# A change to a kernel

A Trainium2 kernel in raw Bass. Each change is traced through the code before it is run; then its result is given, and at the end why.

## The inputs

From the reference program:

~~~python
kernel_name = 'mk_recurrent_d1_jaxref_r4_2a51d3'
~~~

The reference program's inputs, by name, type and shape:

~~~text
L0_attn_x: float32 [8, 512, 512]
L0_attn_Wq: float32 [512, 256]
L0_attn_Wk: float32 [512, 256]
L0_attn_Wkg1: float32 [512, 16]
L0_attn_Wkg2: float32 [16, 256]
L0_attn_bkg2: float32 [256]
L0_attn_Wv: float32 [512, 512]
L0_attn_Wg: float32 [512, 512]
L0_attn_bg: float32 [512]
L0_attn_Wo: float32 [512, 512]
L0_attn_ln1_w: float32 [512]
L0_attn_ln2_w: float32 [512]
L0_attn_W1: float32 [512, 1408]
L0_attn_W3: float32 [512, 1408]
L0_attn_W2: float32 [1408, 512]
L0_ffn_U: float32 [8, 512, 64]
L0_ffn_V: float32 [8, 64, 512]
L0_ffn_W1: float32 [512, 512]
L0_ffn_b1: float32 [512]
L0_ffn_W2: float32 [512, 8]
L0_ffn_b2: float32 [8]
~~~

## The kernel

This version passes the check below. Parts that the changes do not touch are left out, as marked.

~~~python
from contextlib import ExitStack
import concourse.bass as bass
from concourse import mybir
F32 = mybir.dt.float32
F32R = mybir.dt.float32r
ALU = mybir.AluOpType
ACT = mybir.ActivationFunctionType
AX = mybir.AxisListType.X
EXP_LN_SET = "natural_log_exp_and_others"
SILU_SET = "silu_and_others"
P = 128
EPS = 1e-5
GATE_SCALE = 1.0 / 16.0
class Counts:
    def __init__(self, nc, ctx, prefix):
        self.nc, self.ctx, self.prefix, self.sems, self.per = nc, ctx, prefix, {}, {}
    def add(self, name, per=1, ctx=None):
# ... lines 18 to 20 left out
    def sem(self, name):
        return self.sems[name]
    def at(self, name, i, k=None):
        per = self.per[name]
        return self.sems[name], i * per + (per + (per if k is None else k))
# ... lines 26 to 28 left out
    def credits(self, eng):
        for name, sem in self.sems.items():
            eng.sem_inc(sem, self.per[name])
class Regions:
    def __init__(self, counts, name, regions, order, early=()):
        self.counts, self.name, self.regions = counts, name, regions
        self.where, used = {}, [0] * len(regions)
        for n, result in enumerate(order):
            r = n % len(regions)
            used[r] += 1
            self.where[result] = (r, used[r], 1 if early and result not in early else 0)
        for r, n in enumerate(used):
            counts.add(f"{name}{r}_ready", n)
            counts.add(f"{name}{r}_taken", n)
    def region(self, result):
        return self.regions[self.where[result][0]]
    def ready_sem(self, result):
        return self.counts.sem(f"{self.name}{self.where[result][0]}_ready")
    def taken_sem(self, result):
        return self.counts.sem(f"{self.name}{self.where[result][0]}_taken")
    def value(self, what, result, i, less, before):
        r, k, bodies = self.where[result]
        name = f"{self.name}{r}_{what}"
        return self.counts.at(name, i, k - less + (bodies - before) * self.counts.per[name])
    def free(self, result, i):
        return self.value("taken", result, i, 1, 0)
    def ready(self, result, i):
        return self.value("ready", result, i, 0, 0)
    def ready_before(self, result, i):
        return self.value("ready", result, i, 0, 1)
    def taken(self, result, i):
        return self.value("taken", result, i, 0, 0)
    def taken_before(self, result, i):
        return self.value("taken", result, i, 0, 1)
def pass_over(pe, ring, results, i):
    for result in results:
        pe.wait_ge(*ring.free(result, i))
        pe.sem_inc(ring.ready_sem(result), 1)
        pe.sem_inc(ring.taken_sem(result), 1)
def bcast(ap, axis, n):
    shape = list(ap.shape)
    shape.insert(axis, n)
    return ap.unsqueeze(axis).broadcast_to(shape)
def product3(pe, out, terms, first=True, last=True):
    end = len(terms) - 1
    for n, ((lh, ll), (rh, rl)) in enumerate(terms):
        pe.matmul(out, lh, rh, start=first and n == 0, stop=False)
        pe.matmul(out, lh, rl, start=False, stop=False)
        ins = pe.matmul(out, ll, rh, start=False, stop=last and n == end)
    return ins
def loop(eng, n, first, body, peel=False):
    loop_parts(eng, n, {None: first}, lambda i, ahead: body(i, lambda: ahead(None)), peel)
def loop_parts(eng, n, parts, body, peel=False, before=None, skip=None, first=True):
    for part, work in parts.items() if first else ():
# ... lines 83 to 85 left out
    if before:
        before("body")
    if peel:
        body(0, lambda part: parts[part](1))
    with eng.Fori(1 if peel else 0, n - 1) as i:
        body(i, lambda part: parts[part](i + 1))
    body(n - 1, skip or (lambda part: None))
def nothing(i):
    pass
def row(dram, i):
    return dram[bass.ds(i, 1)]
def make_constants(nc, consts, D):
# ... lines 98 to 104 stand in the diff
            def step(ins):
                nonlocal n
                n += 1
                ins.then_inc(s_fill, 1)
                pool.wait_ge(s_fill, n)
            def select(ap, op, base, pattern, cm, fill):
                step(pool.affine_select(out=ap, in_=ap, compare_op=op, fill=fill, base=base,
                                        pattern=pattern, channel_multiplier=cm))
            step(pool.memset(ident, 0.0))
            select(ident, ALU.not_equal, 0, [[-1, P]], 1, 1.0)
# ... lines 115 to 120 stand in the diff
            a = avg32.rearrange("p (a b) -> p a b", b=32)
            select(a, ALU.is_ge, 0, [[-32, 4], [0, 32]], 1, 0.0)
            select(a, ALU.is_ge, 31, [[32, 4], [0, 32]], -1, 0.0)
            step(pool.memset(avg_all, 1.0 / D))
            step(pool.memset(eps, EPS))
            step(pool.memset(ones, 1.0))
def flat(ap):
    return ap.rearrange("p a b -> p (a b)")
def attention_weights(nc, ctx, KT, D, KD, RANK):
    def sb(name, shape, dt=F32):
        return ctx.enter_context(nc.sbuf_tensor("a_" + name, shape, dt))[:]
    w = {name: [sb(name + part, [P, KT, n], F32R) for part in ("hi", "lo")]
         for name, n in (("wkg1", RANK), ("wk", KD), ("wq", KD), ("wv", D), ("wg", D), ("wo", D))}
    w["wkg2"] = sb("wkg2", [P, KD], F32R)
    for name, shape in (("bkg2", [P, KD // P]), ("bg", [P, KT]), ("ln1", [P, KT]),
                        ("stage", [P, 2, D]), ("fold", [P, D // 32, 16]), ("mean", [P, D // 32])):
        w[name] = sb(name, shape)
    return w
def prepare_attention_weights(nc, ctx, pool, w, Wq, Wk, Wkg1, Wkg2, bkg2, Wv, Wg, bg, Wo, ln1_w):
    s_small, s_step = (ctx.enter_context(nc.semaphore(f"aw_{n}")) for n in ("small", "step"))
    s_load = [ctx.enter_context(nc.semaphore(f"aw_load{n}")) for n in range(2)]
    steps = [0]
    def step(ins):
        steps[0] += 1
        ins.then_inc(s_step, 1)
        pool.wait_ge(s_step, steps[0])
# ... lines 147 to 150 left out
    for dst, src in ((w["bkg2"], bkg2), (w["bg"], bg), (w["ln1"], ln1_w)):
        pool.dma_start(dst, src.rearrange("(m p) -> p m", p=P), allow_slow_non_contiguous=True).then_inc(s_small, 16)
    sources = {"wkg1": Wkg1, "wk": Wk, "wq": Wq, "wv": Wv, "wg": Wg, "wo": Wo}
    jobs = [(name, src, kt) for name, src in sources.items() for kt in range(src.shape[0] // P)]
    def load(n):
        _, src, kt = jobs[n]
        pool.dma_start(w["stage"][:, n % 2, 0:src.shape[1]], src[kt * P:(kt + 1) * P, :]).then_inc(s_load[n % 2], 16)
    load(0)
    pool.wait_ge(s_small, 64)
    for at in (0, 32):
        step(pool.tensor_copy(w["wkg2"][at:at + RANK, :], small))
    step(pool.tensor_tensor(w["wkg2"][64:64 + RANK, :], small, w["wkg2"][0:RANK, :].bitcast(F32), ALU.subtract))
    for n, (name, src, kt) in enumerate(jobs):
# ... lines 164 to 181 left out
def phase_f(nc, outer, background, consts, shared, x, U, V, W1, b1, W2, b2, xn_d, r1_d, gate_d):
    ident, eps = consts[0], consts[-1]
    NB, T, D = x.shape
    KT, TT = D // P, T // P
    E, R = U.shape[0], U.shape[2]
    ctx = ExitStack()
    with ctx:
        def sb(name, shape, dt=F32):
            return ctx.enter_context(nc.sbuf_tensor("f_" + name, shape, dt))[:]
# ... lines 191 to 209 left out
        s_w1, s_v, s_u, s_small, s_turned, s_whi, s_wlo, s_next = (
            ctx.enter_context(nc.semaphore(f"fw_{n}")) for n in ("w1", "v", "u", "small", "turned", "hi", "lo", "next"))
        w1_pieces = [(w1_in[:, k, :], w1[0][:, k, :], w1[1][:, k, :]) for k in range(KT)]
        vu_pieces = [(turned[m], w[0][:, m, :], w[1][:, m, :]) for w in (vt, ut) for m in range(KT)]
        count = Counts(nc, ctx, "f")
# ... lines 215 to 221 left out
        dense = Regions(count, "dense", psum[3:8], ["logit"] + vs + hs + us, hs)
        LAST = KT - 1
# ... lines 224 to 228 left out
        def _(sp):
# ... lines 230 to 233 left out
            def weights(_):
                sp.dma_start(w1_in, W1.rearrange("(k p) n -> p k n", p=P)).then_inc(s_w1, 16)
                sp.dma_start(b1_sb, b1.rearrange("(kt p) -> p kt", p=P),
                             allow_slow_non_contiguous=True).then_inc(s_small, 16)
                sp.dma_start(w2, W2.rearrange("(kt p) e -> p kt e", p=P)).then_inc(s_small, 16)
                sp.dma_start(b2_sb, b2.partition_broadcast(P)).then_inc(s_small, 16)
                sp.dma_start(v_in, V.rearrange("(m a) r d -> (a r) m d", a=P // R)).then_inc(s_v, 16)
                for m in range(KT):
                    sp.dma_start(u_in[:, m, :].rearrange("p (k r) -> p k r", r=R),
                                 U[:, m * P:(m + 1) * P, :].rearrange("k p r -> p k r")).then_inc(s_u, 16)
# ... lines 244 to 250 left out
            def body(i, ahead):
# ... lines 252 to 260 left out
        def _(dve):
# ... lines 262 to 294 left out
            def body(i, ahead):
# ... lines 296 to 324 left out
        def _(act):
# ... lines 326 to 355 left out
            def body(i, ahead):
# ... lines 357 to 374 left out
        def _(pe):
            def turn_weights(_):
                pe.wait_ge(*turn.taken(f"xn{LAST}", 0))
                for w, (s_in, need, src) in enumerate(((s_v, 16, v_in), (s_u, 16 * KT, u_in))):
                    pe.wait_ge(s_in, need)
                    for m in range(KT):
                        if w > 0:
                            pe.wait_ge(s_wlo, KT + m + 1)
                        for k in range(KT):
                            ins = pe.transpose(turned[m][:, k * P:(k + 1) * P], src[:, k, m * P:(m + 1) * P], ident)
                        ins.then_inc(s_turned, 1)
                pe.wait_ge(s_wlo, KT + len(vu_pieces))
            def turn_row(i):
                pe.wait_ge(*count.at("norm", i))
                for m in range(KT):
                    pe.wait_ge(*turn.free(f"xn{m}", i))
                    ps = turn.region(f"xn{m}")
                    for t in range(TT):
                        ins = pe.transpose(ps[:, t * P:(t + 1) * P], xt[:, t, m * P:(m + 1) * P], ident)
                    ins.then_inc(turn.ready_sem(f"xn{m}"), 1)
            def linear(i, name, w, src, blocks, split=None):
                for m in blocks:
                    pe.wait_ge(*dense.free(f"{name}{m}", i))
                ps = [dense.region(f"{name}{m}") for m in blocks]
                for k in range(KT):
                    if split:
                        pe.wait_ge(*count.at(split, i, k + 1))
                    for n, m in enumerate(blocks):
                        ins = product3(pe, ps[n], [(tuple(a[:, k, m * P:(m + 1) * P] for a in w),
                                                    tuple(a[:, k, :] for a in src))], first=k == 0, last=k == LAST)
                        if k == LAST:
                            ins.then_inc(dense.ready_sem(f"{name}{m}"), 1)
# ... lines 407 to 410 left out
            def body(i, ahead):
                pe.wait_ge(*dense.taken(f"h{LAST}", i))
                pe.wait_ge(*dense.free("logit", i))
                ps = dense.region("logit")
                for m in range(KT):
                    for t in range(2 * m, min(2 * m + 2, TT)):
                        for k in range(KT):
                            ins = pe.matmul(ps[:, t * E:(t + 1) * E], h1[:, k, t * P:(t + 1) * P], w2[:, k, :],
                                            start=k == 0, stop=k == LAST)
                        if t == TT - 1:
                            ins.then_inc(dense.ready_sem("logit"), 1)
# ... lines 422 to 425 left out
                for m in range(KT):
                    pe.wait_ge(*turn.free(f"alpha{m}", i))
                    ps = turn.region(f"alpha{m}")
                    for t in range(TT):
                        ins = pe.transpose(ps[:, t * P:(t + 1) * P], alpha[:, t, m * P:(m + 1) * P], ident)
                    ins.then_inc(turn.ready_sem(f"alpha{m}"), 1)
# ... lines 432 to 436 left out
            def before(part):
                if part == "h":
                    pe.wait_ge(s_wlo, KT)
                    pass_over(pe, turn, alphas, -1)
                if part in ("h", "body"):
                    pass_over(pe, dense, {"h": ["logit"] + vs, "body": us}[part], -1)
            def skip(part):
                slots, results = {"xn": (turn, xn_parts), "h": (dense, hs)}[part]
                pass_over(pe, slots, results, NB)
# ... lines 446 to 452 stand in the diff
    GR = KD // P
    NC = T // P
    KH, VH = 16, 32
    HG = P // KH
    QD = D // P
    HQ = P // VH
    H64, H32 = P // 2, P // 4
    ctx = ExitStack()
    with ctx:
        def sb(name, shape, dt=F32):
            return ctx.enter_context(nc.sbuf_tensor("a_" + name, shape, dt))[:]
        def pair(name, shape):
            return [sb(name + part, shape, F32R) for part in ("hi", "lo")]
        wkg1, wq, wk, wv, wg, wo = (w[name] for name in ("wkg1", "wq", "wk", "wv", "wg", "wo"))
        RANK = wkg1[0].shape[2]
# ... lines 468 to 470 left out
        r1 = sb("r1", [P, T])
        u = sb("u", [P, T], F32R)
        shape = [P, GR * NC, P]
        k_sb, q_sb = flat(w["stage"]).rearrange("p (c t) -> p c t", t=P), sb("q", shape)
        neg, soft, cum = sb("neg", shape), sb("soft", shape), sb("cum", shape)
        lv64, lv32, dq, dk = sb("lv64", shape), sb("lv32", shape), sb("dq", shape), sb("dk", shape)
# ... lines 477 to 499 stand in the diff
        zs, values = [f"z{g}" for g in range(GR)], [f"v{c}" for c in range(NC)]
        gates, outs = [f"g{m}" for m in range(KT)], [f"o{m}" for m in range(KT)]
        assert GR == 2 and NC == 4
        order = [(None, ["kt0"]), ("k0", ["k0"]), (None, ["ds0", "kt1"]), ("k1", ["k1"]),
                 (None, ["ds1", "var0", "kt2"]), ("q0", ["q0"]), ("q1", ["q1"]), (None, ["ds2", "var1"]),
                 ("u", ["u"]), (None, ["var2"]), ("z", zs), ("v0", values[:1]),
                 (None, ["var3"]), ("v1", values[1:]), ("g", gates),
                 (None, outs), ("body", [])]
# ... lines 508 to 514 stand in the diff
        block = ctx.enter_context(nc.Block())
        def tokens(c):
            return slice(c * P, (c + 1) * P)
        @block.sync
        def _(sp):
# ... lines 520 to 526 left out
            def body(i, ahead):
# ... lines 528 to 533 left out
            sp.sem_inc(count.sem("xa_in"), 16)
            load_r1(0)
            loop_parts(sp, NB, {"xa": load}, body, skip=next_phase, first=False)
            sp.wait_ge(s_next, 16)
        @block.vector
        def _(dve):
            def split(i):
                for m in range(KT):
# ... lines 542 to 551 stand in the diff
                dve.tensor_copy(u[0:RANK], ps).then_inc(count.sem("uhi"), 1)
                dve.tensor_copy(u[64:64 + RANK], ps).then_inc(count.sem("uhi"), 1)
                dve.wait_ge(*count.at("uhi", i))
                dve.tensor_tensor(u[32:32 + RANK], ps, u[0:RANK].bitcast(F32), ALU.subtract).then_inc(dense.taken_sem("u"), 1)
            def sum_gates(i):
                def group(buf, g):
                    return flat(buf[:, g * NC:(g + 1) * NC, :])
                for g in range(GR):
                    dve.wait_ge(*count.at("absz", i, g + 1))
                    dve.wait_ge(*dense.ready(f"z{g}", i))
                    dve.tensor_scalar(group(neg, g), dense.region(f"z{g}"),
                                                          bkg2_sb[:, g:g + 1], 0.0, ALU.add, ALU.min).then_inc(dense.taken_sem(f"z{g}"), 1)
                for g in range(GR):
                    dve.wait_ge(*dense.taken(f"z{g}", i))
# ... lines 566 to 568 left out
                    for gc in range(g * NC, (g + 1) * NC):
                        dve.tensor_tensor_scan(cum[:, gc, :], ones, neg[:, gc, :], 0.0, ALU.mult,
                                                            ALU.add).then_inc(count.sem("cum"), 1)
                dve.wait_ge(*count.at("cum", i))
                for dst, n, ref in ((lv64, P, H64 - 1), (lv32, H64, H32 - 1), (dq, H32, H32 // 2 - 1)):
                    cv = flat(cum).rearrange("p (b t) -> p b t", t=n)
                    dv = flat(dst).rearrange("p (b t) -> p b t", t=n)
                    at = cv[:, :, ref]
# ... lines 577 to 622 stand in the diff
                                dve.scalar_tensor_tensor(new[:, g, :], old[:, g, :],
                                                                        decay[:, gc:gc + 1], new[:, g, :],
                                                                        ALU.mult, ALU.add).then_inc(count.sem("state"), 1)
                            dve.wait_ge(*count.at("state", i, GR * c))
                    else:
                        ahead("u")
                    if c > 0:
                        gated(i, c - 1)
                ahead("gates")
# ... lines 632 to 638 stand in the diff
                    dve.tensor_tensor(xn[:, m, :], dense.region(f"o{m}"), xn[:, m, :],
                                                          ALU.add).then_inc(dense.taken_sem(f"o{m}"), 1)
            def gated(i, c):
                dve.wait_ge(*count.at("rn", i, c + 1))
                dve.tensor_tensor(rn, rn, oc, ALU.mult).then_inc(count.sem("og"), 1)
                dve.wait_ge(*dense.taken(f"g{LAST}", i))
                dve.wait_ge(*count.at("og", i, 2 * c + 1))
                dve.tensor_tensor(rn, rn, gsilu[:, :, tokens(c)], ALU.mult).then_inc(count.sem("og"), 1)
                dve.wait_ge(*count.at("og", i, 2 * c + 2))
                dve.tensor_copy(og_hl[0][:, :, tokens(c)], rn).then_inc(count.sem("oghi"), 1)
                dve.wait_ge(*count.at("oghi", i, c + 1))
# ... lines 650 to 665 stand in the diff
                    pool.tensor_tensor(xa[:, m, :], xa[:, m, :], r1, ALU.mult).then_inc(count.sem("xa"), 1)
# ... lines 667 to 686 stand in the diff
            def half(buf, n, part):
                return flat(buf).rearrange("p (b a t) -> p b a t", a=2, t=n // 2)[:, :, part, :]
            def split(i):
                act.wait_ge(*dense.ready_before(f"g{LAST}", i))
# ... lines 691 to 693 left out
            def fill(name, buf, g, scale):
                def part(i):
                    act.wait_ge(*dense.ready(f"{name}{g}", i))
                    act.activation(flat(buf[:, g * NC:(g + 1) * NC, :]),
                                                            dense.region(f"{name}{g}"), ACT.Copy, scale=scale).then_inc(dense.taken_sem(f"{name}{g}"), 1)
                return part
            def soft_gates(i):
                def group(g):
                    return flat(soft[:, g * NC:(g + 1) * NC, :])
                for g in range(GR):
                    act.wait_ge(*dense.ready(f"z{g}", i))
# ... lines 705 to 711 left out
            def value(i, c):
                act.wait_ge(*dense.ready(f"v{c}", i))
                act.activation(v_tok[:, c, :], dense.region(f"v{c}"), ACT.Copy).then_inc(dense.taken_sem(f"v{c}"), 1)
            def exponentials(i):
# ... lines 716 to 723 left out
                act.activation(dk, dq, ACT.Exp, scale=-GATE_SCALE).then_inc(count.sem("edk"), 1)
                act.wait_ge(*count.at("edk", i))
                act.activation(dq, dq, ACT.Exp, scale=GATE_SCALE).then_inc(count.sem("edq"), 1)
# ... lines 727 to 730 left out
                act.activation(qhat, cum, ACT.Exp, scale=GATE_SCALE).then_inc(count.sem("eqh"), 1)
                act.activation(decay, cum[:, :, P - 1], ACT.Exp, scale=GATE_SCALE).then_inc(count.sem("decay"), 1)
            def output_gate(i):
# ... lines 734 to 737 left out
                for m in range(KT):
                    act.wait_ge(*dense.ready(f"g{m}", i))
                    act.activation(gsilu[:, m, :], dense.region(f"g{m}"), ACT.Silu,
                                                       bias=bg_sb[:, m:m + 1]).then_inc(dense.taken_sem(f"g{m}"), 1)
                act.preload_act_table_set(EXP_LN_SET)
            def body(i, ahead):
                ahead("split")
                for c in range(NC):
                    if c + 1 < NC:
                        act.wait_ge(*dense.ready(f"kt{c}", i))
                        act.activation(flat(kt_sb), dense.region(f"kt{c}")[:, 0:GR * P],
                                                            ACT.Copy).then_inc(dense.taken_sem(f"kt{c}"), 1)
# ... lines 750 to 753 left out
                    act.wait_ge(*mix.ready(c, i))
                    ps = mix.region(c)
                    act.activation(flat(sq), ps, ACT.Square).then_inc(count.sem("sq"), 1)
                    if c > 0:
                        act.wait_ge(*count.at("og", i, 2 * (c - 1) + 1))
                    act.activation(flat(oc), ps, ACT.Copy).then_inc(mix.taken_sem(c), 1)
# ... lines 760 to 764 left out
                act.wait_ge(*dense.taken(f"o{LAST}", i))
                act.dma_start(row(xmid_d, i).rearrange("o p m t -> p (o m) t"), xn).then_inc(count.sem("xmid_out"), 16)
            def inverse_deviation(i, c):
                act.wait_ge(*dense.ready(f"var{c}", i))
# ... lines 769 to 771 left out
                act.activation(flat(rn), ps, ACT.Ln, bias=eps).then_inc(dense.taken_sem(f"var{c}"), 1)
                act.wait_ge(*dense.taken(f"var{c}", i))
                act.activation(rn, rn, ACT.Exp, scale=-0.5).then_inc(count.sem("rn"), 1)
            parts = {"split": split}
            for name, buf, scale in (("k", k_sb, VH ** -0.5), ("q", q_sb, 1.0)):
                for g in range(GR):
                    parts[f"{name}{g}"] = fill(name, buf, g, scale)
            parts.update({"z": soft_gates, "v0": lambda i: value(i, 0), "exponentials": exponentials, "g": output_gate})
            act.preload_act_table_set(EXP_LN_SET)
            loop_parts(act, NB, parts, body)
        @block.tensor
        def _(pe):
            def linear(i, name, w, src, m):
                pe.wait_ge(*dense.free(f"{name}{m}", i))
# ... lines 786 to 810 stand in the diff
                ps = dense.region(f"var{c}")
                pe.matmul(ps, avg32, flat(sq), start=True, stop=True).then_inc(dense.ready_sem(f"var{c}"), 1)
            def keys(i):
                pe.wait_ge(*dense.free("k0", i))
                ps = dense.region("k0")
                for k in range(KT):
                    pe.wait_ge(*count.at("xalo", i, k + 1))
                    ins = product3(pe, ps, [(tuple(a[:, k, 0:P] for a in wk), tuple(a[:, k, :] for a in xa_hl))],
                                   first=k == 0, last=k == LAST)
                ins.then_inc(dense.ready_sem("k0"), 1)
            def inner_gate(i):
                pe.wait_ge(*dense.free("u", i))
                ps = dense.region("u")
                product3(pe, ps[0:RANK], [
                    (tuple(a[:, k, :] for a in wkg1), tuple(a[:, k, :] for a in xa_hl)) for k in range(KT)]).then_inc(dense.ready_sem("u"), 1)
            def key_gates(i):
                pe.wait_ge(*dense.taken("u", i))
                for g in range(GR):
                    pe.wait_ge(*dense.free(f"z{g}", i))
                    ps = dense.region(f"z{g}")
                    pe.matmul(ps, wkg2[:, g * P:(g + 1) * P], u, start=True, stop=True).then_inc(dense.ready_sem(f"z{g}"), 1)
            def value_rows(i, chunks):
                for c in chunks:
                    pe.wait_ge(*dense.free(f"v{c}", i))
                    ps = dense.region(f"v{c}")
                    product3(pe, ps, [
                        (tuple(a[:, k, tokens(c)] for a in xa_hl), tuple(a[:, k, :] for a in wv)) for k in range(KT)]).then_inc(dense.ready_sem(f"v{c}"), 1)
            def output_gates(i):
# ... lines 839 to 846 stand in the diff
                        pe.wait_ge(*count.at("mkh", i))
                        pe.wait_ge(*dense.free(f"kt{c}", i))
                        ps = dense.region(f"kt{c}")
                        for g in range(GR):
                            ins = pe.transpose(ps[:, g * P:(g + 1) * P], khat[:, gcs[g], :], ident)
# ... lines 852 to 866 stand in the diff
                    if c > 0:
# ... lines 868 to 891 stand in the diff
                variance(i, NC - 1)
                ahead("v1")
                ahead("g")
                pe.wait_ge(*count.at("oglo", i))
                for m in range(KT):
                    linear(i, "o", wo, og_hl, m)
            parts = {"k0": keys, "k1": lambda i: linear(i, "k", wk, xa_hl, 1),
                     "q0": lambda i: linear(i, "q", wq, xa_hl, 0), "q1": lambda i: linear(i, "q", wq, xa_hl, 1),
                     "u": inner_gate, "z": key_gates, "v0": lambda i: value_rows(i, range(1)),
                     "v1": lambda i: value_rows(i, range(1, NC)), "g": output_gates}
            loop_parts(pe, NB, parts, body, before=lambda part: pass_over(pe, dense, late.get(part, []), -1),
# ... lines 903 to 909 stand in the diff
    TT = T // P
    AHEAD = 2
    STAGES = 4
    ctx = ExitStack()
    with ctx:
        def sb(name, shape, dt=F32):
            return ctx.enter_context(nc.sbuf_tensor("m_" + name, shape, dt))[:]
        def pair(name, shape):
            return [sb(name + part, shape, F32R) for part in ("hi", "lo")]
# ... lines 919 to 930 left out
        count = Counts(nc, ctx, "m")
# ... lines 932 to 939 left out
        dense = Regions(count, "dense", psum[1:4], late + early + turned, early)
# ... lines 941 to 948 left out
        s_ln2 = ctx.enter_context(nc.semaphore("m_ln2"))
        s_load = [ctx.enter_context(nc.semaphore(f"m_wload{n}")) for n in range(STAGES)]
        s_scaled, s_whi, s_wlo = (ctx.enter_context(nc.semaphore(f"m_w{n}")) for n in ("scaled", "hi", "lo"))
# ... lines 952 to 955 left out
        def _(sp):
# ... lines 957 to 961 left out
            def weights(first, end):
                for n in range(first, end):
                    src = jobs[n][0]
                    if n >= STAGES:
                        sp.wait_ge(s_wlo, n - STAGES + 1)
                    sp.dma_start(stage[n % STAGES], src).then_inc(s_load[n % STAGES], 16)
            def body(i, ahead):
# ... lines 969 to 986 left out
        def _(dve):
            def weights(j):
                if j >= FT:
                    return
                for n in range(3 * j, 3 * j + 3):
                    _, scale, hi, lo = jobs[n]
                    if scale is not None:
                        dve.wait_ge(s_load[n % STAGES], 16 * (n // STAGES + 1))
                        dve.tensor_tensor(stage[n % STAGES], stage[n % STAGES], bcast(scale, 2, P),
                                          ALU.mult).then_inc(s_scaled, 1)
                for n in range(3 * j, 3 * j + 3):
                    _, scale, hi, lo = jobs[n]
                    dve.wait_ge(s_whi, n + 1)
                    dve.tensor_tensor(lo, stage[n % STAGES], hi.bitcast(F32), ALU.subtract).then_inc(s_wlo, 1)
# ... lines 1001 to 1023 left out
            def body(i, ahead):
                first = isinstance(i, int) and i == 0
# ... lines 1026 to 1056 left out
        def _(act):
            def weights(j):
                if j >= FT:
                    return
                for n in range(3 * j, 3 * j + 3):
                    _, scale, hi, _ = jobs[n]
                    if scale is not None:
                        act.wait_ge(s_scaled, scaled_so_far(n))
                    else:
                        act.wait_ge(s_load[n % STAGES], 16 * (n // STAGES + 1))
                    act.activation(hi, stage[n % STAGES], ACT.Copy).then_inc(s_whi, 1)
# ... lines 1068 to 1101 left out
            def body(i, ahead):
                first = isinstance(i, int) and i == 0
# ... lines 1104 to 1133 left out
        def _(pe):
            def mean_square(i):
# ... lines 1136 to 1138 left out
                pe.matmul(ps, avg_all, sq_sum, start=True, stop=True).then_inc(mean.ready_sem("ms"), 1)
            def up(i, j):
                for n, (ab, w) in enumerate((("a", w1), ("b", w3))):
                    pe.wait_ge(s_wlo, 3 * j + n + 1)
                    pe.wait_ge(*dense.free(f"{ab}{j}", i))
                    ps = dense.region(f"{ab}{j}")
                    for k in range(KT):
# ... lines 1146 to 1151 left out
                        ins = pe.matmul(ps, wl, xh, start=False, stop=k == KT - 1)
                    ins.then_inc(dense.ready_sem(f"{ab}{j}"), 1)
            def down(i, j):
# ... lines 1155 to 1157 left out
                for m in range(KT):
                    if j == 0:
                        pe.wait_ge(*acc.free(m, i))
# ... lines 1161 to 1165 left out
                    ins = pe.matmul(ps, ll, rh, start=False, stop=j == FT - 1)
                    if j == FT - 1:
                        ins.then_inc(acc.ready_sem(m), 1)
                if j < FT - 1:
                    ins.then_inc(count.sem("w2"), 1)
# ... lines 1171 to 1173 left out
            def body(i, ahead):
# ... lines 1175 to 1183 left out
                for t in range(TT):
                    pe.wait_ge(*dense.free(f"t{t}", i))
                    ps = dense.region(f"t{t}")
                    for m in range(KT):
                        ins = pe.transpose(ps[:, m * P:(m + 1) * P], gate[:, m, t * P:(t + 1) * P], ident)
                    ins.then_inc(dense.ready_sem(f"t{t}"), 1)
# ... lines 1190 to 1195 left out
            loop_parts(pe, NB, {"ms": mean_square, "up": first_up}, body, before=before, skip=skip)
# ... lines 1197 to 1199 left out
def build(nc, x, Wq, Wk, Wkg1, Wkg2, bkg2, Wv, Wg, bg, Wo, ln1_w, ln2_w, W1, W3, W2, U, V, fW1, fb1, fW2, fb2, out):
    NB, T, D = x.shape
    KT = D // P
    scratch = [nc.dram_tensor(f"scratch_{n}", (NB, P, KT, T), F32, kind="Internal").ap()
               for n in ("xn", "gate", "xmid")]
    xn_d, gate_d, xmid_d = scratch
# ... lines 1206 to 1212 stand in the diff
        with ExitStack() as actx:
            aw = attention_weights(nc, actx, KT, D, Wk.shape[1], Wkg1.shape[1])
            def background(sems, pool):
                prepare_attention_weights(nc, sems, pool, aw, Wq, Wk, Wkg1, Wkg2, bkg2, Wv, Wg, bg, Wo, ln1_w)
            gate_stored = phase_f(nc, ctx, background, consts, shared, x, U, V, fW1, fb1, fW2, fb2, xn_d, r1_d, gate_d)
            xmid_stored = phase_a(nc, ctx, consts, gate_stored, shared, aw, xn_d, r1_d, xmid_d)
        phase_m(nc, consts, xmid_stored, shared, x, xmid_d, gate_d, W1, W3, W2, ln2_w, out)
def kernel(**inputs):
# ... lines 1221 to 1229 left out
    shape = inputs["L0_attn_x"].shape
# ... lines 1231 to 1234 left out
~~~

## The check

Each version is built for the chip and then run in the instruction-level simulator with its race detector on. The run must end, and the outputs must be finite and agree with the reference within bounds. A version can fail by a data race, a semaphore race, a deadlock, NaN or inf, wrong values, a read of memory that it has not written, or a refusal by the build. The simulator fills memory that was never written with NaN and refuses most reads of bytes that still belong to an earlier tile.

## Change 1, to the kernel above

~~~diff
--- before.py
+++ after.py
@@ -98,7 +98,7 @@
     with ExitStack() as ctx:
         s_fill = ctx.enter_context(nc.semaphore("s_fill"))
         block = ctx.enter_context(nc.Block())
-        ident, hmask, causal, avg32, avg_all, ones, eps = consts
+        ident, hmask, parity, causal, avg32, avg_all, ones, eps = consts
         @block.gpsimd
         def _(pool):
             n = 0
@@ -115,6 +115,9 @@
             step(pool.memset(hmask, 1.0))
             select(hmask, ALU.is_ge, 0, [[-16, 8]], 1, 0.0)
             select(hmask, ALU.is_ge, 15, [[16, 8]], -1, 0.0)
+            step(pool.tensor_copy(parity, hmask[:, 0:2]))
+            for h in range(2, 8, 2):
+                step(pool.tensor_tensor(parity, parity, hmask[:, h:h + 2], ALU.add))
             step(pool.memset(causal, 1.0))
             select(causal, ALU.is_ge, 0, [[1, P]], -1, 0.0)
             step(pool.memset(avg32, 1.0 / 32))
@@ -446,7 +449,7 @@
             loop_parts(pe, NB, parts, body, before=before, skip=skip)
         return count.at("gate_out", NB - 1)
 def phase_a(nc, outer, consts, gate_stored, shared, w, xn_d, r1_d, xmid_d):
-    ident, hmask, causal, avg32, _, ones, eps = consts
+    ident, hmask, parity, causal, avg32, _, ones, eps = consts
     NB, _, KT, T = xn_d.shape
     D = KT * P
     KD = w["wkg2"].shape[1]
@@ -477,23 +480,23 @@
         khat, qhat = soft, neg
         decay = sb("decay", [P, GR * NC])
         v_tok = sb("v_tok", [P, NC, D])
-        qx64 = [sb(f"qx64_{g}", [P, HG, H64]) for g in range(GR)]
-        qx32 = [sb(f"qx32_{g}", [P, 2, HG, H32]) for g in range(GR)]
-        qxd = [sb(f"qxd_{g}", [P, 4, HG, H32]) for g in range(GR)]
-        a_sb = [sb(f"a{g}", [P, 2, HG, H64]) for g in range(GR)]
+        qx64 = sb("qx64", [P, GR * NC, 2, H64])
+        qx32 = sb("qx32", [P, GR * NC * 2, 2, H32])
+        qxd = sb("qxd", [P, GR * NC * 4, 2, H32])
+        a_sb = [sb(f"a{n}", [P, 2, GR, 2, P]) for n in range(2)]
         kt_sb = flat(w["fold"]).rearrange("p (g t) -> p g t", g=GR)
         state = [sb(f"state{n}", [P, GR, HG * VH]) for n in range(2)]
         sq, oc, rn = sb("sq", [P, QD, P]), sb("oc", [P, QD, P]), sb("rn", [P, QD, P])
         og_hl = pair("og", [P, KT, T])
         psum = [ctx.enter_context(nc.psum_tensor(f"a_ps{b}", [P, 512], F32))[:] for b in range(4)]
-        ps_att = [ctx.enter_context(nc.psum_tensor(f"a_att{g}", [P, 2, HG, H64], F32))[:] for g in range(2)]
+        ps_att = [ctx.enter_context(nc.psum_tensor(f"a_att{n}", [P, 2, GR, 2, P], F32))[:] for n in range(2)]
         count = Counts(nc, ctx, "a")
         for name, per in (("xa_in", 32), ("xn_in", 16), ("xa", KT), ("xahi", KT), ("xalo", KT), ("uhi", 2),
                           ("absz", GR),
                           ("expz", GR), ("softz", GR), ("logg", GR), ("cum", GR * NC), ("offs", 3),
                           ("offk", 1), ("e64", 2), ("e32", 2), ("edk", 1), ("edq", 1), ("ekh", 1), ("eqh", 1),
-                          ("decay", 1), ("m64", 2), ("m32", 2), ("mdk", 1), ("mdq", 1), ("mkh", 1), ("mqh", 1),
-                          ("qxs", 2 * GR * NC), ("qxd", GR * NC), ("state", GR * (NC - 2)),
+                          ("decay", 1), ("m64", 3), ("m32", 3), ("mdk", 1), ("mdq", 2), ("mkh", 1), ("mqh", 1),
+                          ("state", GR * (NC - 2)), ("first", NC - 1), ("weighing", NC),
                           ("sq", NC), ("rn", NC), ("og", 2 * NC), ("oghi", NC), ("oglo", NC)):
             count.add(name, per)
         count.add("xmid_out", 16, outer)
@@ -508,7 +511,7 @@
         early = {part: results for part, results in order if part}
         late = {order[n + 1][0]: results for n, (part, results) in enumerate(order) if not part}
         dense = Regions(count, "dense", psum[0:3], sum((results for _, results in order), []), sum(early.values(), []))
-        att = Regions(count, "att", ps_att, [f"{c}_{g}" for c in range(NC) for g in range(GR)])
+        att = Regions(count, "att", ps_att, [f"{c}_{n}" for c in range(NC) for n in range(2)])
         mix = Regions(count, "mix", psum[3:4], list(range(NC)))
         LAST = KT - 1
         s_next = ctx.enter_context(nc.semaphore("a_next"))
@@ -542,10 +545,6 @@
                     dve.wait_ge(*count.at("xahi", i, m + 1))
                     dve.tensor_tensor(xa_hl[1][:, m, :], xa[:, m, :],
                                                     xa_hl[0][:, m, :].bitcast(F32), ALU.subtract).then_inc(count.sem("xalo"), 1)
-            def spread_d(i, c, g):
-                gc = g * NC + c
-                q = dq[:, gc, :].rearrange("p (b t) -> p b t", t=H32)
-                dve.tensor_tensor(qxd[g], bcast(q, 2, HG), bcast(bcast(hmask, 1, 4), 3, H32), ALU.mult).then_inc(count.sem("qxd"), 1)
             def inner_gate(i):
                 dve.wait_ge(*dense.ready("u", i))
                 ps = dense.region("u")[0:RANK]
@@ -577,46 +576,54 @@
                     dve.tensor_tensor(dv, cv, bcast(at, 2, n), ALU.subtract).then_inc(count.sem("offs"), 1)
             def weigh_upper(i):
                 dve.wait_ge(*dense.taken(f"q{GR - 1}", i))
-                for name, buf, n in (("64", lv64, P), ("32", lv32, H64)):
-                    for part, src in ((0, k_sb), (1, q_sb)):
-                        b = flat(buf).rearrange("p (b a t) -> p b a t", a=2, t=n // 2)[:, :, part, :]
-                        s = flat(src).rearrange("p (b a t) -> p b a t", a=2, t=n // 2)[:, :, part, :]
-                        dve.wait_ge(*count.at("e" + name, i, part + 1))
-                        dve.tensor_tensor(b, b, s, ALU.mult).then_inc(count.sem("m" + name), 1)
+                for name, buf, n, spread in (("64", lv64, P, qx64), ("32", lv32, H64, qx32)):
+                    def halves(ap, part):
+                        return flat(ap).rearrange("p (b a t) -> p b a t", a=2, t=n // 2)[:, :, part, :]
+                    dve.wait_ge(*count.at("e" + name, i, 1))
+                    dve.tensor_tensor(halves(buf, 0), halves(buf, 0), halves(k_sb, 0),
+                                      ALU.mult).then_inc(count.sem("m" + name), 1)
+                    dve.wait_ge(*count.at("e" + name, i, 2))
+                    for odd in range(2):
+                        dve.scalar_tensor_tensor(spread[:, :, odd, :], halves(buf, 1), parity[:, odd:odd + 1],
+                                                 halves(q_sb, 1), ALU.mult, ALU.mult).then_inc(count.sem("m" + name), 1)
             def weigh_last(i):
                 dve.wait_ge(*count.at("edk", i))
                 dve.tensor_tensor(dk, dk, k_sb, ALU.mult).then_inc(count.sem("mdk"), 1)
                 dve.wait_ge(*count.at("edq", i))
-                dve.tensor_tensor(dq, dq, q_sb, ALU.mult).then_inc(count.sem("mdq"), 1)
-            def first_spread(i):
-                dve.wait_ge(*count.at("mdq", i))
-                for g in range(GR):
-                    spread_d(i, 0, g)
+                def blocks(ap):
+                    return flat(ap).rearrange("p (b t) -> p b t", t=H32)
+                for odd in range(2):
+                    dve.scalar_tensor_tensor(qxd[:, :, odd, :], blocks(dq), parity[:, odd:odd + 1], blocks(q_sb),
+                                             ALU.mult, ALU.mult).then_inc(count.sem("mdq"), 1)
             def clear(_):
                 dve.memset(u.bitcast(F32), 0.0)
                 for ps in ps_att:
-                    for half in range(2):
-                        dve.memset(ps[:, half], 0.0)
+                    for strip in range(2):
+                        dve.memset(ps[:, strip], 0.0)
             def body(i, ahead):
                 ahead("split")
                 for c in range(NC):
                     if c > 0:
                         dve.wait_ge(*mix.ready(c - 1, i))
-                    for g in range(GR):
-                        dve.wait_ge(*att.ready(f"{c}_{g}", i))
-                        ps = att.region(f"{c}_{g}")
-                        cz = causal.rearrange("p (a t) -> p a t", a=2)
-                        dve.tensor_tensor(a_sb[g], ps, bcast(cz, 2, HG), ALU.mult).then_inc(att.taken_sem(f"{c}_{g}"), 1)
-                        if c + 1 < NC:
-                            spread_d(i, c + 1, g)
+                    for n in range(2):
+                        dve.wait_ge(*att.ready(f"{c}_{n}", i))
+                        ps = att.region(f"{c}_{n}").rearrange("p s g o t -> p (s g o) t")
+                        dve.tensor_tensor(a_sb[n].rearrange("p s g o t -> p (s g o) t"), ps, bcast(causal, 1, 4 * GR),
+                                          ALU.mult).then_inc(att.taken_sem(f"{c}_{n}"), 1)
                     if c + 1 < NC:
                         new, old = state[(c + 1) % 2], state[c % 2]
                         dve.wait_ge(*dense.ready(f"ds{c}", i))
-                        ds = dense.region(f"ds{c}").rearrange("p (g h v) -> p g h v", g=GR, v=VH)
-                        dve.tensor_tensor(new.rearrange("p g (h v) -> p g h v", v=VH), ds,
-                                                               bcast(bcast(hmask, 1, GR), 3, VH), ALU.mult).then_inc(dense.taken_sem(f"ds{c}"), 1)
-                        dve.wait_ge(*dense.taken(f"ds{c}", i))
+                        ds = dense.region(f"ds{c}")[:, 0:GR * 2 * VH].rearrange("p (g o v) -> p g o v", g=GR, v=VH)
+                        for g in range(GR):
+                            ins = dve.tensor_tensor(new[:, g, :].rearrange("p (h o v) -> p h o v", o=2, v=VH),
+                                                    bcast(ds[:, g], 1, HG // 2),
+                                                    bcast(hmask.rearrange("p (h o) -> p h o", o=2), 3, VH), ALU.mult)
+                            if g == 0:
+                                ins.then_inc(count.sem("first"), 1)
+                        ins.then_inc(dense.taken_sem(f"ds{c}"), 1)
                         if c > 0:
+                            dve.wait_ge(*count.at("first", i, c + 1))
+                            dve.wait_ge(*dense.taken(f"ds{c}", i))
                             dve.wait_ge(*count.at("decay", i))
                             for g in range(GR):
                                 gc = g * NC + c
@@ -632,7 +639,6 @@
                 gated(i, NC - 1)
                 ahead("upper")
                 ahead("last")
-                ahead("spread")
                 dve.wait_ge(*count.at("xn_in", i))
                 for m in range(KT):
                     dve.wait_ge(*dense.ready(f"o{m}", i))
@@ -650,16 +656,9 @@
                 dve.tensor_tensor(og_hl[1][:, :, tokens(c)], rn,
                                                 og_hl[0][:, :, tokens(c)].bitcast(F32), ALU.subtract).then_inc(count.sem("oglo"), 1)
             loop_parts(dve, NB, {"clear": clear, "split": split, "u": inner_gate, "gates": sum_gates,
-                                 "upper": weigh_upper, "last": weigh_last, "spread": first_spread}, body)
+                                 "upper": weigh_upper, "last": weigh_last}, body)
         @block.gpsimd
         def _(pool):
-            def spread(i, c, g):
-                gc = g * NC + c
-                pool.tensor_tensor(qx64[g], bcast(lv64[:, gc, H64:P], 1, HG), bcast(hmask, 2, H64),
-                                                ALU.mult).then_inc(count.sem("qxs"), 1)
-                q = lv32[:, gc, :].rearrange("p (b a t) -> p b a t", a=2, t=H32)[:, :, 1, :]
-                pool.tensor_tensor(qx32[g], bcast(q, 2, HG), bcast(bcast(hmask, 1, 2), 3, H32),
-                                                ALU.mult).then_inc(count.sem("qxs"), 1)
             def scale(i):
                 pool.wait_ge(*count.at("xa_in", i))
                 for m in range(KT):
@@ -667,20 +666,12 @@
             def body(i, ahead):
                 pool.wait_ge(*count.at("cum", i))
                 pool.tensor_tensor(khat, cum, bcast(cum[:, :, P - 1], 2, P), ALU.subtract).then_inc(count.sem("offk"), 1)
-                pool.wait_ge(*count.at("m64", i))
-                pool.wait_ge(*count.at("m32", i))
-                for g in range(GR):
-                    spread(i, 0, g)
                 pool.wait_ge(*dense.taken(f"q{GR - 1}", i))
                 pool.wait_ge(*count.at("ekh", i))
                 pool.tensor_tensor(khat, khat, k_sb, ALU.mult).then_inc(count.sem("mkh"), 1)
                 pool.wait_ge(*count.at("eqh", i))
                 pool.tensor_tensor(qhat, qhat, q_sb, ALU.mult).then_inc(count.sem("mqh"), 1)
                 ahead("scale")
-                for c in range(1, NC):
-                    for g in range(GR):
-                        pool.wait_ge(*att.ready(f"{c - 1}_{g}", i))
-                        spread(i, c, g)
             loop_parts(pool, NB, {"scale": scale}, body)
         @block.scalar
         def _(act):
@@ -786,25 +777,32 @@
                 ps = dense.region(f"{name}{m}")
                 product3(pe, ps, [
                     (tuple(a[:, k, m * P:(m + 1) * P] for a in w), tuple(a[:, k, :] for a in src)) for k in range(KT)]).then_inc(dense.ready_sem(f"{name}{m}"), 1)
-            def weights(i, c, g):
-                gc = g * NC + c
-                pe.wait_ge(*att.free(f"{c}_{g}", i))
-                ps = att.region(f"{c}_{g}")
+            def weights(i, c):
+                for n in range(2):
+                    pe.wait_ge(*att.free(f"{c}_{n}", i))
                 pe.wait_ge(*count.at("m64", i))
                 pe.wait_ge(*count.at("m32", i))
                 pe.wait_ge(*count.at("mdk", i))
-                pe.wait_ge(*count.at("qxs", i, 2 * (GR * c + g) + 2))
-                pe.wait_ge(*count.at("qxd", i, GR * c + g + 1))
-                def block_product(s, half, at, n, keys, q):
-                    return pe.matmul(ps[s:s + H32, half, :, at:at + n], keys[:, gc, s:s + H32], q, start=True,
-                                     stop=True, tile_position=(0, s))
-                for s in (0, H32):
-                    block_product(s, 1, 0, H64, lv64, qx64[g])
-                for b in range(2):
-                    block_product(H64 * b, b, H32, H32, lv32, qx32[g][:, b])
-                for b in range(4):
-                    ins = block_product(H32 * b, b // 2, H32 * (b % 2), H32, dk, qxd[g][:, b])
-                ins.then_inc(att.ready_sem(f"{c}_{g}"), 1)
+                pe.wait_ge(*count.at("mdq", i))
+                pe.sem_inc(count.sem("weighing"), 1)
+                def block_product(strip, g, s, at, keys, q):
+                    rows = slice(H32 * strip, H32 * (strip + 1))
+                    ps = att.region(f"{c}_{strip // 2}")
+                    return pe.matmul(ps[s:s + H32, strip % 2, g, :, at:at + q.shape[2]],
+                                     keys[rows, g * NC + c, s:s + H32], q[rows], start=True, stop=True,
+                                     tile_position=(H32 * strip, s))
+                for g in range(GR):
+                    gc = g * NC + c
+                    q64, q32, qd = qx64[:, gc], qx32[:, 2 * gc:2 * gc + 2], qxd[:, 4 * gc:4 * gc + 4]
+                    for s, at, keys, q in ((0, H64, lv64, q64), (H32, H64, lv64, q64), (H64, H64 + H32, lv32, q32[:, 1]),
+                                           (H64 + H32, H64 + H32, dk, qd[:, 3]),
+                                           (0, H32, lv32, q32[:, 0]), (H32, H32, dk, qd[:, 1]), (H64, H64, dk, qd[:, 2]),
+                                           (0, 0, dk, qd[:, 0])):
+                        for strip in range(4):
+                            ins = block_product(strip, g, s, at, keys, q)
+                            if g == GR - 1 and (s, at) == (0, 0) and strip == 1:
+                                ins.then_inc(att.ready_sem(f"{c}_0"), 1)
+                ins.then_inc(att.ready_sem(f"{c}_1"), 1)
             def variance(i, c):
                 pe.wait_ge(*count.at("sq", i, c + 1))
                 pe.wait_ge(*dense.free(f"var{c}", i))
@@ -839,8 +837,7 @@
                 for m in range(KT):
                     linear(i, "g", wg, xa_hl, m)
             def body(i, ahead):
-                for g in range(GR):
-                    weights(i, 0, g)
+                weights(i, 0)
                 for c in range(NC):
                     gcs = [g * NC + c for g in range(GR)]
                     if c + 1 < NC:
@@ -852,15 +849,17 @@
                         ins.then_inc(dense.ready_sem(f"kt{c}"), 1)
                         for part in (("k0",), ("k1",), ("q0", "q1"))[c]:
                             ahead(part)
-                        for g in range(GR):
-                            weights(i, c + 1, g)
+                        weights(i, c + 1)
                         pe.wait_ge(*dense.taken(f"kt{c}", i))
                         pe.wait_ge(*dense.free(f"ds{c}", i))
                         ps = dense.region(f"ds{c}")
                         for g in range(GR):
-                            n = HG * VH
-                            ins = pe.matmul(ps[:, g * n:(g + 1) * n], kt_sb[:, g, :], v_tok[:, c, g * n:(g + 1) * n],
-                                            start=True, stop=True)
+                            for strip in range(4):
+                                n, at = 2 * VH, H32 * strip
+                                h = g * HG + 2 * strip
+                                ins = pe.matmul(ps[at:at + H32, g * n:(g + 1) * n], kt_sb[:, g, at:at + H32],
+                                                v_tok[:, c, h * VH:h * VH + n], start=True, stop=True,
+                                                tile_position=(0, at))
                         ins.then_inc(dense.ready_sem(f"ds{c}"), 1)
                     if c + 1 == NC:
                         ahead("u")
@@ -868,24 +867,25 @@
                         variance(i, c - 1)
                     pe.wait_ge(*mix.free(c, i))
                     ps = mix.region(c).rearrange("p (q t) -> p q t", t=P)
-                    for g in range(GR):
-                        pe.wait_ge(*att.taken(f"{c}_{g}", i))
+                    for n in range(2):
+                        pe.wait_ge(*att.taken(f"{c}_{n}", i))
                     if c > 0:
                         pe.wait_ge(*count.at("mqh", i))
                     if c == 1:
                         pe.wait_ge(*dense.taken("ds0", i))
                     if c > 1:
                         pe.wait_ge(*count.at("state", i, GR * (c - 1)))
-                    for quad in range(QD):
-                        g, first_head = quad * HQ // HG, quad * HQ % HG
-                        if c > 0:
+                    if c > 0:
+                        for quad in range(QD):
+                            g, first_head = quad * HQ // HG, quad * HQ % HG
                             pe.matmul(ps[:, quad, :], state[c % 2][:, g, first_head * VH:(first_head + HQ) * VH],
-                                      qhat[:, gcs[g], :], start=True, stop=True, skip_group_check=True)
-                        for j in range(HQ):
-                            h = quad * HQ + j
-                            ins = pe.matmul(ps[VH * j:VH * (j + 1), quad, :], v_tok[:, c, VH * h:VH * (h + 1)],
-                                            a_sb[g][:, :, first_head + j, :], start=c == 0, stop=True,
-                                            tile_position=(0, VH * j), skip_group_check=c > 0)
+                                      qhat[:, gcs[g], :], start=quad == 0, stop=True, skip_group_check=True)
+                    for h in range(QD * HQ):
+                        quad, j = h // HQ, h % HQ
+                        strip, odd = h % HG // 2, h % 2
+                        ins = pe.matmul(ps[VH * j:VH * (j + 1), quad, :], v_tok[:, c, VH * h:VH * (h + 1)],
+                                        a_sb[strip // 2][:, strip % 2, h // HG, odd, :], start=c == 0, stop=True,
+                                        tile_position=(0, VH * j), skip_group_check=c > 0)
                     ins.then_inc(mix.ready_sem(c), 1)
                 ahead("z")
                 ahead("v0")
@@ -903,7 +903,7 @@
                        skip=lambda part: pass_over(pe, dense, early[part], NB))
         return count.at("xmid_out", NB - 1)
 def phase_m(nc, consts, xmid_stored, shared, x, xmid_d, gate_d, W1, W3, W2, ln2_w, out):
-    ident, avg_all, eps = consts[0], consts[4], consts[-1]
+    ident, avg_all, eps = consts[0], consts[5], consts[-1]
     NB, _, KT, T = xmid_d.shape
     D, F = W1.shape
     FT = F // P
@@ -1206,7 +1206,7 @@
     r1_d = nc.dram_tensor("scratch_r1", (NB, T), F32, kind="Internal").ap()
     with ExitStack() as ctx:
         consts = [ctx.enter_context(nc.sbuf_tensor(n, s, F32))[:] for n, s in (
-            ("ident", [P, P]), ("hmask", [P, 8]), ("causal", [P, P]), ("avg32", [P, P]), ("avg_all", [P, P]),
+            ("ident", [P, P]), ("hmask", [P, 8]), ("parity", [P, 2]), ("causal", [P, P]), ("avg32", [P, P]), ("avg_all", [P, P]),
             ("ones", [P, P]), ("eps", [P, 1]))]
         make_constants(nc, consts, D)
         shared = [ctx.enter_context(nc.sbuf_tensor(n, [P, KT, T], F32))[:] for n in ("row0", "row1", "row2")]
~~~

### Trace

1. Hunks, in order.
- Constants: a new tile `parity` [P,2], filled on Pool from `hmask`. `consts` grows to 8 entries and `avg_all` moves to index 5.
- Buffers: `qx64`, `qx32` and `qxd` become one tile each. `a_sb` and `ps_att` become [P,2,GR,2,P].
- Counts: `qxs` and `qxd` go. `first` (3) and `weighing` (4) arrive. `m64` and `m32` become 3, `mdq` becomes 2.
- `att` results are `{c}_{n}`, where n is a pair of strips.
- DVE: `spread_d` and `first_spread` go. `weigh_upper` and `weigh_last` write the spread queries. The mask and state writes change.
- Pool: `spread` and its waits go.
- PE: `weights` uses 32-row tiles, `ds` uses 32-column tiles, and the mix start flags and order change.

2. Constants. `hmask[p,h]` is 1 where p//16 == h. `parity` starts as columns 0:2, then adds 2:4, 4:6 and 6:8, so `parity[p,odd]` is 1 where (p//16)%2 == odd. Each write goes through `step`, which waits on `s_fill`. Names are unpacked in list order: ident 0, hmask 1, parity 2, causal 3, avg32 4, avg_all 5. `consts[5]` is therefore right, and `consts[-1]` is still `eps`.

3. Space. `qx64` is 8·2·64·4 = 4096 B, as the old pair was. `qx32` is 16·2·32·4 = 4096 B and `qxd` is 32·2·32·4 = 8192 B, both unchanged. Each `a_sb` is 2·2·2·128·4 = 4096 B, unchanged. Only `parity` adds 8 B before any padding. PSUM is four 2 KiB tiles plus two of 4096 B, so eight banks.

4. `weigh_upper`. For lv64, `halves(buf,1)` is [P,8,64] and `spread[:, :, odd, :]` is [P,8,64]. For lv32 both are [P,16,32]. `qxd[:, :, odd, :]` is [P,32,32], like `blocks(dq)`. The operation is (in0·parity)·q, with every operand in SBUF starting at partition 0. Increments are 1+2 on `m64` and `m32` and 2 on `mdq`, matching the new counts. The e-waits still come first: 1 before the key half, 2 before the query half.

5. Can DVE overwrite `qx64` for row i+1 while PE reads row i? `ahead("upper")` follows the chunk loop, which waited `att.ready("3_1", i)`. That increment sits on the last matmul of `weights(i, 3)`, and matmuls complete in program order. The same wait protects `qx32`, `qxd`, `dk` and the key halves, since `sum_gates` also runs after the loop.

6. `weights`, geometry. For g=0, c=0, the pair (s=0, at=64) with strip=3 takes `keys[96:128, 0, 0:32]` and `q[96:128]` [32,2,64], writing `ps[0:32, 1, 0, :, 64:128]` of region 1 at tile (96,0). Row start and column start match the operands. The eight entries cover (0,64), (32,64), (64,96), (96,96), (0,32), (32,32), (64,64), (0,0): every upper block once. The other blocks keep the zeros of `clear`, whose DVE memsets precede the `m64` increments on that in-order queue. Strip s holds heads 2s and 2s+1, which `parity` separates.

7. Do two row tiles meet in one PSUM bank? The Trainium skill, on PSUM, says different row tiles may not access one bank at once. One `strip % 2` slice is 2·2·128·4 = 2048 B, exactly one bank. Strips 0 and 1 own the two banks of region 0, strips 2 and 3 those of region 1. No bank is shared. Every product is a single `start=True`, so clearing written-bits loses no sum.

8. Is `att.ready(f"{c}_0")` raised too soon? It is on the last strip-1 product of g=1, (0,0); strip 0's last was issued just before, and TensorE completes matmuls in program order. Afterwards PE writes only strips 2 and 3, in region 1, while DVE reads region 0. Next time round, `att.free` for both regions waits for DVE's `taken`.

9. Mask. `ps` becomes [P,8,128], `causal` broadcasts over 4·GR = 8, and `a_sb` is viewed identically. PE reads `a_sb[strip//2][:, strip%2, h//HG, odd, :]`. For h=13: g=1, strip 2, odd 1, region 1 slice 0, which is the product above. PE waits both `att.taken`. DVE's next overwrite follows `mix.ready(c-1)`, or the `rn` wait at a row's end.

10. `ds`. For g=1, strip=2: `kt_sb[:, 1, 64:96]` against v columns 12·32 to 14·32 goes to `ps[64:96, 64:128]` at tile (0,64). These are column tiles with full rows, so sharing a bank is allowed. All 128 columns that DVE reads are written. State [p, h', v] takes o = h'%2 times `hmask[p,h']`, the correct block.

11. State waits. At c=0 no wait follows, but nothing on DVE reads `state[1]` until c=1, where `first` ≥ 2 and `taken("ds1")` follow both earlier writes on the FIFO. Then `new` g=0 is covered by `first` and g=1 by `taken`. At c=2 `first` is 3. PE at c=1 waits `taken("ds0")`, raised by the g=1 write behind g=0.

12. Mix. For c>0, quad 0 has `start=True` with M=128, clearing the bank's bits in all quadrants. Quads 1 to 3 then find clear bits and overwrite. The 16 head matmuls have start False and find set bits, so they add. A `start=True` on each quad would now wipe earlier bits, and `start=quad == 0` avoids that. For c=0 each head product stands alone.

13. Removed Pool waits (`m64`, `m32`, `att.ready`). Could Pool run into row i+1 early? Its body waits `cum(i+1)`, which DVE raises in `ahead("gates")`, after all chunks. `scale` keeps its `xa_in` wait. Is `q_sb` refilled before DVE or Pool has read it? PE issues `q0` for i+1 at c=2, after waiting `m64`, `m32` and `mdq`, and `mqh` at c=1. `k0` at c=0 follows `mdk` and `mkh`. `cum` is protected through `mkh`, PE, and DVE's later waits.

14. `weighing` is incremented four times a row; no printed line waits on it, so nothing can hang or race there. The ACT and SP lines left out cannot be checked for other uses. No new wait precedes its producer: `mdq`, `mdk` and `m32` all come from DVE's previous `ahead`.

15. Weighing. No fault was found. The riskiest access is the concurrent row-tiled writes into `ps_att`. It is closed by `ps = att.region(f"{c}_{strip // 2}")` with `strip % 2`, one bank per strip. A builder limit on row position 96 remains possible, though the skill permits 0/32/64/96. The forecast is that the version will pass.

Verdict before the run: it passes the check (chance of passing: 80 in 100).

### Result

The version passed the check.

## Why change 1 passed

A near version failed with a data race:

~~~text
RaceCondition: Single-core race (core 0)
READ(parity) without proper synchronization with prior op WRITE(parity) which is Pool instruction #12, but this READ is only synchronized with Pool instructions through #11.
Prior Instruction I-66 :  PL TensorTensor wait:S[s_fill]>=6 out=[dt.float32@parity_set:[[2, 128], [1, 2]]] in=[dt.float32@parity_set:[[2, 128], [1, 2]], dt.float32@hmask_set+2:[[8, 128], [1, 2]]] op=AluOpType.add  update:S[s_fill]++1
Current Instruction I-68 :  PL TensorTensor wait:S[s_fill]>=3 out=[dt.float32@parity_set:[[2, 128], [1, 2]]] in=[dt.float32@parity_set:[[2, 128], [1, 2]], dt.float32@hmask_set+4:[[8, 128], [1, 2]]] op=AluOpType.add  update:S[s_fill]++1
~~~

From that version to this one:

~~~diff
--- before.py
+++ after.py
@@ -117,6 +117,6 @@
             select(hmask, ALU.is_ge, 15, [[16, 8]], -1, 0.0)
             step(pool.tensor_copy(parity, hmask[:, 0:2]))
-            for n in range(2, 8, 2):
-                step(pool.tensor_tensor(parity, parity, hmask[:, n:n + 2], ALU.add))
+            for h in range(2, 8, 2):
+                step(pool.tensor_tensor(parity, parity, hmask[:, h:h + 2], ALU.add))
             step(pool.memset(causal, 1.0))
             select(causal, ALU.is_ge, 0, [[1, P]], -1, 0.0)
~~~

The fragile place is the counter in the constant fill. The Pool function has `n = 0`, and `step` declares `nonlocal n`, adds 1 and emits `pool.wait_ge(s_fill, n)`. The parity loop stands in that same function. With `for h in range(2, 8, 2):` the loop leaves the counter alone. Six steps precede the first add (two for `ident`, three for `hmask`, the copy), so the waits after the three adds are 7, 8 and 9.

The near version wrote `for n in range(2, 8, 2):`, which rebinds the counter. I-66, the first add, still stands behind `s_fill>=6`. For it `n` was set to 2, so `step` then waited only for 3. That value was already passed, and I-68 carries `s_fill>=3`. I-68 reads `parity`, which I-66 writes, and no semaphore wait orders the two; the message names this pair. The loop would end with the counter at 7 instead of 9, leaving later fill waits two short (not run).

The rule comes from the code and the message: here each step's wait is meant to equal the increments issued so far, and the checker wants a Pool write covered by a wait or an explicit drain before a later Pool instruction reads it. All operands here start at partition 0, so each core would reread its own 16 partitions. Harm on a chip from the near version was not run.

The trace in hindsight. Step 2 was the deciding place and closed it only in part: "Each write goes through `step`, which waits on `s_fill`" is true, but the value waited for was never counted, and a loop variable named `n` would have passed the same sentence. The reasons for the remaining risks hold. The build and run settle the doubt in step 15 about row position 96 for builder and simulator only. Step 14 left unseen ACT and SP uses of the counts open; the passing run met no failure there.

To carry over. When a loop is added inside a function whose nested helper keeps a wait counter through `nonlocal`, check that the loop variable does not rebind that counter, and recount the emitted wait values against the increments.
